# A change to a kernel

A Trainium2 kernel in raw Bass. Each change is traced through the code before it is run; then its result is given, and at the end why.

## The inputs

From the reference program:

~~~python
kernel_name = 'mk_flamingo_gated_d2_seqx_r8_063f41'
~~~

The reference program's inputs, by name, type and shape:

~~~text
x: float32 [8, 56, 128]
ctx_768: float32 [8, 1500, 96]
g_xattn: float32 [2]
g_ffn: float32 [2]
L0_xattn_Wq: float32 [128, 128]
L0_xattn_bq: float32 [128]
L0_xattn_Wk: float32 [96, 128]
L0_xattn_bk: float32 [128]
L0_xattn_Wv: float32 [96, 128]
L0_xattn_bv: float32 [128]
L0_xattn_Wo: float32 [128, 128]
L0_xattn_bo: float32 [128]
L0_ffn_g1: float32 [128]
L0_ffn_g2: float32 [128]
L0_ffn_Wq: float32 [128, 128]
L0_ffn_Wkc: float32 [32, 128]
L0_ffn_Wvc: float32 [32, 128]
L0_ffn_Wo: float32 [128, 128]
L0_ffn_Wr: float32 [8, 128]
L0_ffn_expert_bias: float32 [8]
L0_ffn_sW1: float32 [128, 128]
L0_ffn_sW2: float32 [128, 128]
L0_ffn_sW3: float32 [128, 128]
L0_ffn_eW1: float32 [8, 128, 128]
L0_ffn_eW2: float32 [8, 128, 128]
L0_ffn_eW3: float32 [8, 128, 128]
L1_xattn_W_d2v: float32 [128, 96]
L1_xattn_b_d2v: float32 [128]
L1_xattn_W_img: float32 [128, 128]
L1_xattn_b_img: float32 [128]
L1_xattn_W_txt: float32 [128, 128]
L1_xattn_b_txt: float32 [128]
L1_xattn_W_att0: float32 [64, 128]
L1_xattn_b_att0: float32 [64]
L1_xattn_W_att1: float32 [64, 128]
L1_xattn_b_att1: float32 [64]
L1_xattn_W_f1: float32 [512, 256]
L1_xattn_b_f1: float32 [512]
L1_xattn_W_f2: float32 [128, 512]
L1_xattn_b_f2: float32 [128]
L1_ffn_W_fc: float32 [512, 128]
L1_ffn_W_proj: float32 [128, 512]
~~~

## The kernel

This version passes the check below. Parts that the changes do not touch are left out, as marked.

~~~python
from contextlib import ExitStack
import numpy as np
import concourse.bass as bass
from concourse import mybir
F32 = mybir.dt.float32
F16 = mybir.dt.float16
ALU = mybir.AluOpType
ACT = mybir.ActivationFunctionType
AX = mybir.AxisListType
RMAX = bass.bass_isa.ReduceOp.max
RADD = bass.bass_isa.ReduceOp.add
B, SQ, D = 8, 56, 128
CTX, DC = 1500, 96
H, DH = 16, 8
TP = 64
TOK = B * TP
BLK = TOK // 128
NT, KT = 12, 125
NC, CW = 3, 500
G, HG = 4, 4
QC = H * SQ
PAIR = 2 * SQ
NS = (H // 2) * NC
VG = [3, 3, 3, 3, 2, 2]
VW = 27
E, FF = 8, 128
RUN = 2 * BLK
MAGIC = 12582912.0
OFF = 1536.0
MAGIC16 = MAGIC + float(0x6600)
ONES = float(np.array([0x3C003C00], np.uint32).view(np.float32)[0])
LAYOUT_A = [("wq", G * 96), ("wk", 128), ("wv", 6 * VW), ("bq", G), ("mask", HG), ("ident", 128),
            ("d2v", 128), ("gates", 4), ("count", 7), ("bias", 12)]
LAYOUT_B = [("img", 128), ("txt", 128), ("att", 128), ("f1", 1024), ("f2", 512),
# ... lines 35 to 38 left out
BIAS = {"d2v": 0, "img": 1, "att": 2, "attdup0": 3, "attdup1": 4, "txt": 5, "f1": 6, "f2": 10}
TERN = ["d2v", "img", "txt", "att0", "att1", "f1", "f2"]
def places(layout):
    at, out = 0, {}
    for name, cols in layout:
        out[name] = (at, at + cols)
        at += cols
    return out, at
def build(nc, d_ctx, d_x, d_a, d_b, d_out):
    pa, na = places(LAYOUT_A)
    pb, nb = places(LAYOUT_B)
    assert nb % (B - 2) == 0
    WBC = nb // (B - 2)
    with ExitStack() as ctx:
        def sb(name, shape, dt=F32):
            return ctx.enter_context(nc.sbuf_tensor(name, shape, dt))
        sems = {}
        def S(name):
            if name not in sems:
                sems[name] = ctx.enter_context(nc.semaphore(name))
            return sems[name]
        wa = sb("wa", [128, na])
        wb = sb("wb", [128, nb])
        ctxf = sb("ctxf", [128, B, CTX])
        arena = sb("arena", [128, 13296])
        ks = [arena[:, 3000 * p:3000 * p + 3000].bitcast(F16).rearrange("r (g n) -> r g n", g=G) for p in range(2)]
        vs = [arena[:, 6000 + 2304 * p:8304 + 2304 * p].rearrange("r (t g c) -> r t g c", t=NT, g=6) for p in range(2)]
        pt = [arena[:, 10608 + QC * p:10608 + QC * (p + 1)] for p in range(3)]
        kvn = arena[:, 0:B * NT * 128].rearrange("r (n c) -> r n c", c=128)
        ct = [sb(f"ct{p}", [97, CTX]) for p in range(2)]
        yq = [sb("yq0", [128, CTX]), sb("yq1", [128, CTX])]
        k12 = sb("k12", [128, 2, CTX], F16)
# ... lines 71 to 91 left out
        def small(n):
            small_at[0] += n
            assert small_at[0] <= 512
            return sm[:, small_at[0] - n:small_at[0]]
        x3 = x1
        oflat = o0[:, :, :].rearrange("r b n -> r (b n)")
# ... lines 98 to 106 left out
        hh = wb[:, pb["w1"][0]:pb["w1"][0] + 2048]
        lt = wb[0:KT, pb["w1"][0]:pb["w1"][0] + NT * 128]
        lp = [y[:, :].rearrange("r (c n) -> r c n", c=NC) for y in yq]
        mqp = fusb[:, 0:16 * SQ]
        mqt = [ct[j // 2][0:SQ, 512 * (j % 2):512 * (j % 2) + 512] for j in range(BLK)]
        mqo = x2
        PS = ctx.enter_context(nc.psum_tensor("PS", [128, 8, 512], F32))
        PB, SR, STB, PVB = 0, 1, 3, 7
        def wA(n, r=128):
            return wa[0:r, pa[n][0]:pa[n][1]]
        def wB(n, r=128):
            return wb[0:r, pb[n][0]:pb[n][1]]
        ident = wA("ident")
        def bias(n, k=0):
            return wA("bias")[:, BIAS[n] + k:BIAS[n] + k + 1]
        tcol = {"d2v": 0, "img": 128, "txt": 256, "att": 384, "f1": 512, "f2": 1536}
        def T(n, w):
            return tq[:, tcol[n]:tcol[n] + w]
        def f16view(y, lo, n, rows=128):
            return y[0:rows, lo:lo + n].bitcast(F16)[:, 0:2 * n:2]
        bqs = small(G)
        tg = small(4)
# ... lines 129 to 147 left out
        gv_sb = arena[0:SQ, 12288:12288 + 256]
        hE = [A0[:, :], nat[:, :]]
        qavg = sb("qavg", [128, B], F16)
        hq = ctxf[:, 0, 0:1024].bitcast(F16)
        gt = {k: small(32) for k in ("a", "b", "c", "d")}
        gc = {k: small(4) for k in ("m", "v0", "v1", "t", "w0", "w1", "e1", "z")}
        def weight_abs(k):
            if k == "d2v":
                return wA("d2v", DC), DC
            if k in ("att0", "att1"):
                i = int(k[3])
                return wB("att")[:, 64 * i:64 * i + 64], 128
            return wB(k), 128
        def ternary_out(k):
            if k in ("att0", "att1"):
                i = int(k[3])
                return T("att", 128)[:, 64 * i:64 * i + 64]
            if k == "d2v":
                return T("d2v", 128)[0:DC, :]
            return T(k, pb[k][1] - pb[k][0])
        block = ctx.enter_context(nc.Block())
        def over(eng, lo, hi, body):
            turns = (hi - lo) // 2
            if turns > 1:
                with eng.Fori(0, turns) as i:
                    body(i * 2 + lo, lo % 2)
                    body(i * 2 + (lo + 1), (lo + 1) % 2)
            else:
                turns = 0
            for n in range(lo + 2 * turns, hi):
                body(n, n % 2)
        def pipeline(eng, step):
            step(-1, 1, False, True, True)
            over(eng, 0, B - 2, lambda b, p: step(b, p, True, True, True))
            step(B - 2, (B - 2) % 2, True, True, False)
            step(B - 1, (B - 1) % 2, True, False, False)
        VALUES, KEYS, FEATURES, TURN = (0, 1, 2, 3), (5, 6, 7), (8, 9, 11), 10
        PIECES = range(1, 9)
        def values(t, attend, prepare):
            if not prepare:
                return []
            if not attend:
                return range(4) if t == 0 else []
            return [VALUES.index(t)] if t in VALUES else []
        def piece_bank(j, attend):
            return SR + (j % 2 if attend else j % (PVB - SR))
        FIRST = (SR, SR + 1, PVB)
        IMG = B
        BESIDE = {"x1": [0], "ln": [1], "rms1": [2], "q": [3], "s": [4], "pt": [5], "o": [6, 7], "out": [8, 9],
                  "rms2": [10], "logits": [11], "gate": [12, 13], 0: [14], 1: [15], 2: [16], 3: [17]}
        ORDER = [E] + list(range(E))
        @block.sync
        def _(sp):
            sp.dma_start(wa[:, :], d_a).then_inc(S("wa_loaded"), 16)
            sp.dma_start(x[:, :, :], d_x).then_inc(S("x_loaded"), 16)
            for n in range(2):
                sp.dma_start(ct[n][:, :], d_ctx[:, n, :]).then_inc(S("ct_loaded"), 16)
                sp.wait_ge(S("ct_loaded"), 16 * (n + 1))
            def stack(n, p, reload):
                sp.wait_ge(S("attended"), n + 1)
                sp.wait_ge(S("k2_ready"), n * NC + NC)
                for g in range(G):
                    if reload and g == G - 1:
                        sp.wait_ge(S("y_ready"), n)
                    for slot, part in enumerate((0, 0, 1)):
                        sp.dma_start(ks[p][32 * slot:32 * slot + 32, g, :],
                                     k12[32 * g:32 * g + 32, part, :]).then_inc(S(f"stacked{g}"), 16)
            def step(b, p, attend, prepare, keys):
                if prepare:
                    stack(b + 1, 1 - p, attend and keys)
                if attend and keys:
                    sp.dma_start(ct[p][:, :], d_ctx[:, b + 2, :]).then_inc(S("ct_loaded"), 16)
                    sp.dma_start(wb[:, bass.ds(b * WBC, WBC)], d_b[:, bass.ds(b * WBC, WBC)])\
                        .then_inc(S("wb_loaded"), 16)
                if prepare:
                    sp.wait_ge(S("mhl_ready"), b + 2)
                    for r in range(2):
                        sp.dma_start(qd[1 - p][96 + r:97 + r, :].rearrange("o (a n) -> o a n", a=H // 2),
                                     mhl[:, r, :]).then_inc(S("m_sent"), 16)
            pipeline(sp, step)
# ... lines 228 to 231 left out
        def _(pool):
            chain = [0]
            def link(ins):
                chain[0] += 1
                ins.then_inc(S("pool_link"), 1)
                pool.wait_ge(S("pool_link"), chain[0])
# ... lines 238 to 242 left out
            pool.sem_inc(S("consts"), 1)
            for name, n in (("attended", 2), ("o_copied", 2), ("stacked0", 48), ("stacked1", 48), ("stacked2", 48), ("stacked3", 48), ("m_sent", 32), ("pv_made", 3),
                            ("p_ready", 2), ("vis_made", 2 * NC), ("vis_ready", NC), ("img_made", 2), ("img_ready", 2), ("kv_made", 2),
                            ("kv_ready", 2), ("kvn_made", 2 * NC), ("kvn_ready", 2)):
                pool.sem_inc(S(name), n)
            def rstd(name, nth, src, out, add):
                pool.wait_ge(S(name + "_stats"), nth)
                pool.tensor_scalar(out, src, add, None, ALU.add).then_inc(S(name + "_eps"), 1)
                pool.wait_ge(S(name + "_eps"), nth)
                pool.tensor_tensor(out, out, half[:, 0:4], ALU.pow).then_inc(S(name + "_rstd"), 1)
                pool.wait_ge(S(name + "_rstd"), nth)
            def allmax(k):
                pool.wait_ge(S(k + "_amax"), 1)
                pool.partition_all_reduce(bit[k]["all"], bit[k]["am"], 128, RMAX).then_inc(S(k + "_allmax"), 1)
                pool.wait_ge(S(k + "_allmax"), 1)
            def allsum(k, cols):
                pool.wait_ge(S(k), 1)
                pool.partition_all_reduce(sall[:, cols], sabs[:, cols], 128, RADD).then_inc(S(k + "_all"), 1)
                pool.wait_ge(S(k + "_all"), 1)
            def ln(i):
                rstd("ln", i + 1, lns[i]["mv"].rearrange("r (n t) -> r n t", t=2)[:, :, 1], lns[i]["rs"], 1e-5)
            ln(0)
            def ones_of(p):
                link(pool.memset(arena[96:98, 3000 * p:3000 * p + 3000], ONES))
            ones_of(0)
            for p in range(2):
                link(pool.memset(vs[p][:, :, :, VW:32], 1.0))
            pool.sem_inc(S("ones"), 1)
            allsum("sabs_d2v", slice(0, 1))
            pool.wait_ge(S("wa_loaded"), 16)
            pool.tensor_copy(mask16[:, :], wA("mask", 96)).then_inc(S("mask_ready"), 1)
            def step(b, p, attend, prepare, keys):
                if not prepare:
                    return
                q = 1 - p
                pool.wait_ge(S("mask_ready"), 1)
                pool.wait_ge(S("qsel_ready"), 1)
                pool.wait_ge(S("ct_loaded"), b * 16 + 32)
                pool.wait_ge(S("attended"), b + 2)
                pool.wait_ge(S("vis_made"), b * NC + 2 * NC)
                dst = qd[q][0:96, :].rearrange("r (g h n) -> r g h n", g=G, h=HG)
                src = qsel[:, :, bass.ds((b + 1) * TP, SQ)].unsqueeze(2).broadcast_to([96, G, HG, SQ])
                msk = mask16[:, :].unsqueeze(1).unsqueeze(3).broadcast_to([96, G, HG, SQ])
                pool.tensor_tensor(dst, src, msk, ALU.mult).then_inc(S("qd_ready"), 1)
                if not attend:
                    ones_of(1)
                    allmax("ctx")
                pool.wait_ge(S("ctx_scaled"), 1)
                pool.tensor_scalar(yq[q][0:DC, :], ct[q][0:DC, :], bit["ctx"]["r"][0:DC], MAGIC16,
                                   ALU.mult, ALU.add).then_inc(S("y_ready"), 1)
            pipeline(pool, step)
# ... lines 294 to 299 left out
            def beside(point):
                if IMG in BESIDE[point]:
                    allmax("img")
# ... lines 303 to 308 left out
            rstd("rms", 1, rms[0]["ss"], rms[0]["rs"], 1e-6)
            link(pool.memset(fz[0][64:128], 0.0))
            pool.memset(fz[1][0:64], 0.0).then_inc(S("fz_zeroed"), 1)
            pool.wait_ge(S("fz_zeroed"), 1)
            for point in ("q", "s", "pt", "o", "out"):
                beside(point)
            rstd("rms", 2, rms[1]["ss"], rms[1]["rs"], 1e-6)
            for point in ("rms2", "logits", "gate"):
                beside(point)
            ln(2)
            allmax("txt")
            allmax("f1")
            allmax("f2")
            ln(3)
        @block.scalar
        def _(act):
            act.wait_ge(S("wa_loaded"), 16)
            act.activation(tg, wA("gates"), ACT.Tanh).then_inc(S("gates_ready"), 1)
            act.activation(bqs, wA("bq"), ACT.Copy, scale=DH ** -0.5).then_inc(S("bqs_ready"), 1)
            act.wait_ge(S("turn"), 1)
            act.activation(turned[:, :], PS[:, PB, :], ACT.Copy).then_inc(S("turned"), 1)
            def keys_out(n, c, bank=PB):
                act.wait_ge(S("k_made"), n * NC + (c + 1))
                for g in range(G):
                    act.wait_ge(S(f"stacked{g}"), n * 48 + 48)
                act.activation(k12[:, 0, CW * c:CW * c + CW], PS[:, bank, 0:CW], ACT.Copy).then_inc(S("k1_ready"), 1)
            act.wait_ge(S("bqs_ready"), 1)
            for c in range(NC):
                keys_out(0, c, FIRST[c])
            for g in range(G):
                act.wait_ge(S("q_made"), g + 1)
                act.activation(qf[g], PS[0:96, STB + g, :], ACT.Identity, bias=bqs[0:96, g:g + 1],
                               scale=DH ** -0.5).then_inc(S("qf_ready"), 1)
            act.wait_ge(S("ones"), 1)
            def step(b, p, attend, prepare, keys):
                q = 1 - p
                for t in range(NT):
                    if attend:
                        act.wait_ge(S("st_made"), b * NT + (t + 1))
                        act.wait_ge(S("pv_made"), b * NT + (t + 1))
                        act.activation(pt[t % 3][0:KT, :].rearrange("r (k n) -> r k n", k=2),
                                       PS[0:KT, STB + 2 * (t % 2):STB + 2 * (t % 2) + 2, 0:448],
                                       ACT.Exp).then_inc(S("p_ready"), 1)
                    for j in values(t, attend, prepare):
                        act.wait_ge(S("v_made"), b * 4 + (4 + j + 1))
                        act.wait_ge(S("o_copied"), b + 2)
                        act.activation(vs[q][0:KT, 3 * j:3 * j + 3, :, 0:VW],
                                       PS[0:KT, PB if attend else STB + j, 0:3 * 6 * VW].rearrange("r (t g c) -> r t g c", t=3, g=6),
                                       ACT.Copy).then_inc(S("v_ready"), 1)
                    if not attend and t == 0:
                        act.wait_ge(S("stacked2"), 96)
                        for c in range(4):
                            act.dma_start(ctxf[:, 0:6, :].rearrange("r b n -> r (b n)")[:, 2250 * c:2250 * c + 2250],
                                          d_ctx[0:DC].rearrange("r b n -> (r b n)").rearrange("(r n) -> r n", r=128)
                                          [:, 2250 * c:2250 * c + 2250]).then_inc(S(f"abs{c}_loaded"), 16)
                    if attend and t in FEATURES:
                        c = FEATURES.index(t)
                        act.wait_ge(S("vis_made"), b * NC + (2 * NC + c + 1))
                        act.wait_ge(S("ctx_scaled"), 1)
                        act.activation(ctxf[:, bass.ds(b, 1), CW * c:CW * c + CW],
                                       PS[:, PB:PB + 1, 0:CW], ACT.Identity, bias=bias("d2v"),
                                       scale=bit["ctx"]["s"]).then_inc(S("vis_ready"), 1)
                    if keys and t in KEYS:
                        keys_out(b + 2, KEYS.index(t))
            pipeline(act, step)
            def feature(name, n, sc, bi, **kw):
                act.wait_ge(S(name + "_made"), n + 3)
                act.activation(ctxf[:, n, :].rearrange("r (c k) -> r c k", c=NC), PS[:, 5:8, 0:CW],
                               ACT.Identity, bias=bi, scale=sc, **kw).then_inc(S(name + "_ready"), 1)
            def beside(point):
                for m in BESIDE.get(point, ()):
                    if m == 0:
                        act.wait_ge(S("vis_scaled"), 1)
                    if m < IMG:
                        feature("img", m, bit["vis"]["s"], bias("img"), accum_out=avg[:, m:m + 1])
                    if m == IMG + 1:
                        act.wait_ge(S("img_scaled"), 1)
                    if IMG < m <= IMG + B:
                        n = m - IMG - 1
                        for j in range(NC):
                            act.wait_ge(S("kvn_made"), n * NC + (2 * NC + j + 1))
                            act.activation(kvn[0:KT, n * NT + 4 * j:n * NT + 4 * j + 4, :],
                                           PS[0:KT, 3 + (n * NC + j) % 2, :].rearrange("r (t c) -> r t c", t=4), ACT.Copy)\
                                .then_inc(S("kvn_ready"), 1)
                        feature("kv", n, satt, bias("att"))
# ... lines 394 to 398 left out
            act.wait_ge(S("mqa_q"), 1)
            act.activation(qt[:, :], PS[:, 1, :], ACT.Copy, scale=32 ** -0.5).then_inc(S("qt_ready"), 1)
            beside("s")
            act.wait_ge(S("mqa_shift"), 1)
# ... lines 403 to 405 left out
            for j in range(2):
                act.activation(mqt[j], PS[0:SQ, j, :], ACT.Copy)\
                    .then_inc(S("mqa_pt_out"), 1)
            act.wait_ge(S("mqa_o"), 1)
            act.activation(mqo[:, :], PS[:, 0, :], ACT.Copy).then_inc(S("mqa_ot_out"), 1)
            beside("o")
            beside("out")
# ... lines 413 to 428 left out
            act.wait_ge(S("turn"), 4)
            act.activation(turned[:, :], PS[:, 0, :], ACT.Copy).then_inc(S("turned"), 1)
            act.wait_ge(S("txt_made"), 1)
            act.wait_ge(S("txt_scaled"), 1)
# ... lines 433 to 435 left out
            act.wait_ge(S("fz_zeroed"), 1)
            act.activation(fz[0][0:64, :], PS[0:64, 7, :], ACT.Copy, scale=D ** -0.5).then_inc(S("fz_ready"), 1)
            def exp_of(k):
                act.wait_ge(S("l_max"), k + 1)
                if k >= 2:
                    act.wait_ge(S("l_turned"), k - 1)
                act.activation(lp[k % 2], PS[:, 0:3, 0:CW], ACT.Exp, bias=lam[:, k:k + 1],
                               accum_out=lal[:, k:k + 1]).then_inc(S("l_exp"), 1)
            exp_of(0)
            for k in range(RUN + 2):
                if 1 <= k <= RUN:
                    act.wait_ge(S("l_turned"), k)
                    if k >= 2:
                        act.wait_ge(S("l_pv"), k - 1)
                    act.activation(lt[:, 0:1024].rearrange("r (c n) -> r c n", c=2), PS[0:KT, 3:5, :], ACT.Copy)\
                        .then_inc(S("lt_ready"), 1)
                if k + 1 < RUN:
                    exp_of(k + 1)
                if 1 <= k <= RUN:
                    j = (k - 1) % BLK
                    act.wait_ge(S("l_pv"), k)
                    if k > BLK:
                        act.wait_ge(S("r_spread"), k - BLK)
                    act.activation(turned[:, 64 * j:64 * j + 64], PS[:, 6, 64 * j:64 * j + 64], ACT.Copy)\
                        .then_inc(S("r_ready"), 1)
                if 2 <= k < BLK + 2:
                    lo = 128 * (k - 2)
                    act.wait_ge(S("folded"), k)
                    act.activation(fz[1][64:128, lo:lo + 128], PS[64:128, 7, 256:384], ACT.Copy,
                                   scale=D ** -0.5).then_inc(S("fz_ready"), 1)
            for f in range(4):
# ... lines 467 to 473 left out
            act.wait_ge(S("turn"), 5)
            act.activation(turned[:, :], PS[:, 0, :], ACT.Copy).then_inc(S("turned"), 1)
            for f in range(4):
                act.wait_ge(S("fc_relu"), f + 1)
# ... lines 478 to 480 left out
        def _(pe):
            def mm(out, lhsT, rhs, start=True, stop=True, **kw):
                return pe.matmul(out, lhsT, rhs, start=start, stop=stop, **kw)
            def turn(name, src, bank, after, nth=1):
                pe.wait_ge(S(after), nth)
                for k in range(BLK):
                    last = pe.transpose(PS[:, bank, 128 * k:128 * k + 128], src[:, 128 * k:128 * k + 128], ident)
                last.then_inc(S(name), 1)
            pe.wait_ge(S("wa_loaded"), 16)
            turn("turn", nat, PB, "ln_ready")
            pe.wait_ge(S("turned"), 1)
            def keys_of(n, p, c, bank=PB):
                pe.wait_ge(S("ct_loaded"), n * 16 + 16)
                mm(PS[:, bank, 0:CW], wA("wk", 97), ct[p][:, CW * c:CW * c + CW]).then_inc(S("k_made"), 1)
            for c in range(NC):
                keys_of(0, 0, c, FIRST[c])
            for g in range(G):
                mm(PS[0:96, STB + g, :], wA("wq")[:, 96 * g:96 * g + 96], turned[:, :]).then_inc(S("q_made"), 1)
            pe.wait_ge(S("qf_ready"), G)
            pe.wait_ge(S("ones"), 1)
            def step(b, p, attend, prepare, keys):
                q = 1 - p
                def scores_of(t):
                    if t == 0:
                        pe.wait_ge(S("m_sent"), b * 32 + 64)
                    pe.wait_ge(S("p_ready"), b * NT + (t + 1))
                    for g in range(G):
                        last = mm(PS[0:KT, STB + 2 * (t % 2) + g // 2, 224 * (g % 2):224 * (g % 2) + 224],
                                  ks[p][0:98, g, KT * t:KT * t + KT], qd[p][:, 224 * g:224 * g + 224])
                    last.then_inc(S("st_made"), 1)
                    if t == NT - 1:
                        pe.wait_ge(S("st_made"), b * NT + NT)
                        pe.sem_inc(S("attended"), 1)
                def weighted(t):
                    if t == 0:
                        pe.wait_ge(S("o_copied"), b + 2)
                        pe.wait_ge(S("v_ready"), b * 4 + 4)
                    pe.wait_ge(S("p_ready"), b * NT + (t + 3))
                    at = 0
                    for g, n in enumerate(VG):
                        lo = 168 * (g // 4)
                        last = mm(PS[32 * (g % 4):32 * (g % 4) + 32, PVB, lo:lo + SQ * n],
                                  vs[p][0:KT, t, g, :], pt[t % 3][0:KT, SQ * at:SQ * (at + n)],
                                  start=(t == 0 and g < 4), stop=(t == NT - 1), skip_group_check=True)
                        at += n
                    last.then_inc(S("pv_made"), 1)
                def piece(j):
                    if attend:
                        pe.wait_ge(S("s_maxed"), b * NS + (NS + j + 1))
                    elif j >= PVB - SR:
                        pe.wait_ge(S("s_maxed"), j + 3 - (PVB - SR))
                    h2, c = j // NC, j % NC
                    if h2 % 2 == 0 and c == 0:
                        pe.wait_ge(S(f"stacked{h2 // 2}"), b * 48 + 144)
                    mm(PS[0:PAIR, piece_bank(j, attend), 0:CW], qd[q][0:96, PAIR * h2:PAIR * h2 + PAIR],
                       ks[q][0:96, h2 // 2, CW * c:CW * c + CW]).then_inc(S("s_made"), 1)
                def preparation(t):
                    for j in values(t, attend, prepare):
                        if attend and j:
                            pe.wait_ge(S("v_ready"), b * 4 + (4 + j))
                        elif attend:
                            pe.wait_ge(S("mhl_ready"), b + 1)
                            pe.wait_ge(S("vis_ready"), b * NC + NC)
                        for k in range(3):
                            u = 3 * j + k
                            last = mm(PS[0:KT, PB if attend else STB + j, 162 * k:162 * k + 162],
                                      ct[q][:, KT * u:KT * u + KT], wA("wv", 97))
                        last.then_inc(S("v_made"), 1)
                    if keys and t in KEYS:
                        c = KEYS.index(t)
                        if c:
                            pe.wait_ge(S("k2_ready"), b * NC + (2 * NC + c))
                        else:
                            pe.wait_ge(S("v_ready"), b * 4 + 8)
                            if not attend:
                                pe.wait_ge(S("turned"), 1)
                        keys_of(b + 2, p, c)
                    if prepare and t == TURN:
                        if attend:
                            pe.wait_ge(S("vis_ready"), b * NC + (NC + 2))
                        else:
                            pe.wait_ge(S("k2_ready"), 2 * NC)
                        pe.wait_ge(S("mneg_ready"), b + 2)
                        pe.transpose(PS[0:H // 2, PB, 0:PAIR], mneg[:, :], ident[0:PAIR, 0:PAIR]).then_inc(S("m_turned"), 1)
                    if attend and t in FEATURES:
                        c = FEATURES.index(t)
                        if c == 0:
                            pe.wait_ge(S("y_ready"), b + 1)
                            pe.wait_ge(S("tern_d2v"), 1)
                            pe.wait_ge(S("consts"), 1)
                            if keys:
                                pe.wait_ge(S("k2_ready"), b * NC + 3 * NC)
                            elif prepare:
                                pe.wait_ge(S("v_ready"), b * 4 + 8)
                            else:
                                pe.wait_ge(S("vis_ready"), b * NC + NC)
                        elif c == 2 and prepare:
                            pe.wait_ge(S("mhl_ready"), b + 2)
                        else:
                            pe.wait_ge(S("vis_ready"), b * NC + (NC + c))
                        mm(PS[:, PB, 0:CW], T("d2v", 128)[0:DC], f16view(yq[p], CW * c, CW, DC), stop=False)
                        mm(PS[:, PB, 0:CW], T("d2v", 128)[0:DC], negoff[0:DC, :], start=False)\
                            .then_inc(S("vis_made"), 1)
                preparation(0)
                if attend:
                    scores_of(0)
                for t in range(NT):
                    if prepare and t in PIECES:
                        j = 3 * PIECES.index(t)
                        if j == 0:
                            pe.wait_ge(S("qd_ready"), b + 2)
                            if not attend:
                                pe.wait_ge(S("v_ready"), 4)
                        piece(j)
                    if attend and t + 1 < NT:
                        scores_of(t + 1)
                    if prepare and t in PIECES:
                        piece(j + 1)
                    if t:
                        preparation(t)
                    if prepare and t in PIECES:
                        piece(j + 2)
                    if attend:
                        weighted(t)
            pipeline(pe, step)
            pe.wait_ge(S("o_copied"), B + 2)
            pe.wait_ge(S("vis_ready"), B * NC + NC)
            pe.wait_ge(S("wb_loaded"), 16 * (B - 2))
            for i in range(3):
                last = mm(PS[:, 0, 0:448], wB("selL")[:, 128 * i:128 * i + 128], o0[:, :, SQ * i:SQ * i + SQ], i == 0, i == 2)
            last.then_inc(S("sums_made"), 1)
            for i in range(2):
                last = mm(PS[0:64, 2, 0:448], wB("selL1", 64)[:, 64 * i:64 * i + 64], o1[:, :, SQ * i:SQ * i + SQ], i == 0, i == 1)
            last.then_inc(S("sums_made"), 1)
            for i in range(3):
                mm(PS[:, 1, 0:448], wB("selD")[:, 128 * i:128 * i + 128], o0[:, :, SQ * i:SQ * i + SQ], i == 0, i == 2)
            for i in range(2):
                last = mm(PS[0:64, 3, 0:448], wB("selD1", 64)[:, 64 * i:64 * i + 64], o1[:, :, SQ * i:SQ * i + SQ],
                          i == 0, i == 1)
            last.then_inc(S("heads_split"), 1)
            pe.wait_ge(S("on_ready"), 1)
            for k in range(BLK):
                mm(PS[:, 4, 128 * k:128 * k + 128], on0[:, 2 * k:2 * k + 2, :], wB("wo")[:, 0:128], stop=False)
                last = mm(PS[:, 4, 128 * k:128 * k + 128], on1[:, 2 * k:2 * k + 2, :], wB("wo", 64)[:, 128:256], start=False)
            last.then_inc(S("attn_out"), 1)
            def product(name, w, n, c):
                if c == 0:
                    pe.wait_ge(S(name + "_quant"), n + 1)
                    pe.wait_ge(S(name + "_ready"), n + 2)
                mm(PS[:, 5 + c, 0:CW], w, f16view(yq[n % 2], CW * c, CW), stop=False)
                last = mm(PS[:, 5 + c, 0:CW], w, negoff[:, :], start=False)
                if c == NC - 1:
                    last.then_inc(S(name + "_made"), 1)
            def keys_natural(n, j):
                pe.wait_ge(S("kvn_ready"), n * NC + (j + 1))
                bank = 3 + (n * NC + j) % 2
                mm(PS[0:KT, bank, :], negoff[:, 0:KT], T("att", 128).unsqueeze(1).broadcast_to([128, 4, 128]), stop=False,
                   skip_group_check=True)
                for k in range(4):
                    u = 4 * j + k
                    last = mm(PS[0:KT, bank, 128 * k:128 * k + 128], f16view(yq[n % 2], KT * u, KT), T("att", 128),
                              start=False, skip_group_check=True)
                last.then_inc(S("kvn_made"), 1)
            def beside(point):
                for m in BESIDE.get(point, ()):
# ... lines 646 to 650 left out
                    for c in range(NC):
                        if m < IMG:
                            product("img", T("img", 128), m, c)
                        elif 0 <= n < B:
                            if c == 0:
                                pe.wait_ge(S("kv_quant"), n + 1)
# ... lines 657 to 706 left out
            def gate_of(i):
                e = ORDER[i]
                if i:
                    pe.wait_ge(S("silu_ready"), i)
                mm(PS[:, 0, :], wB("w1")[:, 128 * e:128 * e + 128], turned[:, :]).then_inc(S("w1_made"), 1)
# ... lines 712 to 732 left out
            def l_scores(k):
                i, j = k // BLK, k % BLK
                if i:
                    pe.wait_ge(S("fz_ready"), j + 2)
                if k:
                    pe.wait_ge(S("l_exp"), k)
                for c in range(NC):
                    for a in range(2):
                        b = 2 * j + a
                        last = mm(PS[64 * a:64 * a + 64, c, 0:CW], fz[i][:, TP * b:TP * b + TP],
                                  ctxf[:, b, CW * c:CW * c + CW])
                last.then_inc(S("l_made"), 1)
            def l_weighted(k):
# ... lines 746 to 749 left out
                for t in range(NT):
                    for a in range(2):
                        b = 2 * j + a
                        last = mm(PS[64 * a:64 * a + 64, 6, 64 * j:64 * j + 64],
                                  kvn[0:KT, b * NT + t, 64 * i:64 * i + 64],
                                  lt[:, 128 * t + 64 * a:128 * t + 64 * a + 64], t == 0, t == NT - 1,
                                  skip_group_check=True)
                last.then_inc(S("l_pv"), 1)
            l_scores(0)
            for k in range(RUN + 1):
# ... lines 760 to 767 left out
                if k < RUN:
# ... lines 769 to 772 left out
                    for t in range(NT):
                        last = pe.transpose(PS[0:KT, 3 + t // 4, 128 * (t % 4):128 * (t % 4) + 128],
                                            flat[:, KT * t:KT * t + KT], ident)
                    last.then_inc(S("l_turned"), 1)
                if k >= 1:
                    j = (k - 1) % BLK
                    pe.wait_ge(S("r_ready"), k)
                    if k < BLK + 2:
                        pe.wait_ge(S("fz_ready"), k)
                    else:
                        pe.wait_ge(S("fused_ready"), k)
                    mm(PS[:, 7, 0:64], wB("dupA"), turned[:, 64 * j:64 * j + 64])
# ... lines 785 to 807 left out
        def _(dve):
            chain = [0]
            def link(ins):
                chain[0] += 1
                ins.then_inc(S("dve_link"), 1)
                dve.wait_ge(S("dve_link"), chain[0])
# ... lines 814 to 828 left out
            def ternary(names):
                c = slice(TERN.index(names[0]), TERN.index(names[-1]) + 1)
                link(dve.tensor_tensor(wsc[:, c], sall[:, c], wA("count")[:, c], ALU.mult))
                link(dve.tensor_scalar(wsc[:, c], wsc[:, c], 1e-5, None, ALU.max))
                dve.tensor_scalar(thr[:, c], wsc[:, c], 0.5, None, ALU.mult)
                link(dve.tensor_scalar(nthr[:, c], wsc[:, c], -0.5, None, ALU.mult))
                for n in names:
                    k = TERN.index(n)
                    w, rows = weight_abs(n)
                    cols = w.shape[-1]
# ... lines 839 to 842 left out
            def scales(k, w):
# ... lines 844 to 847 left out
                if w == "att":
                    for i in range(2):
                        j = TERN.index(f"att{i}")
                        r = slice(64 * i, 64 * i + 64)
                        dve.tensor_tensor(satt[r], t["isc"][r], wsc[r, j:j + 1], ALU.mult)
# ... lines 853 to 857 left out
                    last = dve.tensor_copy(t["s"], satt)
                else:
                    j = TERN.index(w)
                    last = dve.tensor_tensor(t["s"], t["isc"], wsc[:, j:j + 1], ALU.mult)
                last.then_inc(S(k + "_scaled"), 1)
                dve.wait_ge(S(k + "_scaled"), 1)
            def valid(ap):
                return ap.rearrange("r (b q) -> r b q", q=TP)[:, :, 0:SQ]
            dve.memset(mxp[:, :], 0.0).then_inc(S("s_maxed"), 2)
            dve.wait_ge(S("x_loaded"), 16)
            ln(0, x[:, :, :].rearrange("r k c -> r (k c)"), nat)
            dve.wait_ge(S("wa_loaded"), 16)
            dve.wait_ge(S("sabs_zero"), 1)
            dve.tensor_reduce(sabs[0:DC, 0:1], wA("d2v", DC), AX.X, ALU.add, apply_absolute_value=True)\
                .then_inc(S("sabs_d2v"), 1)
            def keys_rest(n, c, bank=PB):
                dve.wait_ge(S("k1_ready"), n * NC + (c + 1))
                dve.tensor_tensor(k12[:, 1, CW * c:CW * c + CW], PS[:, bank, 0:CW], k12[:, 0, CW * c:CW * c + CW],
                                  ALU.subtract).then_inc(S("k2_ready"), 1)
# ... lines 877 to 883 left out
            def magnitude(c):
                dve.wait_ge(S(f"abs{c}_loaded"), 16)
                last = dve.tensor_reduce(amp[:, c:c + 1], ctxf[:, 0:6, :].rearrange("r b n -> r (b n)")
                                         [:, 2250 * c:2250 * c + 2250], AX.X, ALU.max, apply_absolute_value=True)
                if c == 3:
                    link(last)
                    dve.tensor_reduce(bit["ctx"]["am"], amp, AX.X, ALU.max).then_inc(S("ctx_amax"), 1)
                    dve.wait_ge(S("sabs_d2v_all"), 1)
                    ternary(["d2v"])
                    dve.sem_inc(S("tern_d2v"), 1)
                    scales("ctx", "d2v")
            def step(b, p, attend, prepare, keys):
                for t in range(NT):
                    for i in range(3):
                        if prepare and t in PIECES:
                            j = 3 * PIECES.index(t) + i
                            dve.wait_ge(S("s_made"), b * NS + (NS + j + 1))
                            dve.tensor_reduce(mxp[:, j:j + 1], PS[0:PAIR, piece_bank(j, attend), 0:CW], AX.X, ALU.max)\
                                .then_inc(S("s_maxed"), 1)
                    if keys and t in KEYS:
                        keys_rest(b + 2, KEYS.index(t))
                    if not prepare and t == 0:
                        dve.wait_ge(S("wb_loaded"), 16 * (B - 2))
                        for k in TERN[1:]:
                            w, rows = weight_abs(k)
                            last = dve.tensor_reduce(sabs[:, TERN.index(k):TERN.index(k) + 1], w, AX.X, ALU.add,
                                                     apply_absolute_value=True)
                        last.then_inc(S("sabs_rest"), 1)
                        dve.wait_ge(S("sabs_rest_all"), 1)
                        ternary(TERN[1:])
                        dve.sem_inc(S("tern_rest"), 1)
                    if prepare and t == TURN - 1:
                        dve.wait_ge(S("s_maxed"), b * NS + (2 * NS + 2))
                        dve.tensor_reduce(mneg[:, :], mxp[:, :].rearrange("r (h c) -> r h c", c=NC), AX.X, ALU.max,
                                          negate=True).then_inc(S("mneg_ready"), 1)
                    if prepare and t == TURN:
                        dve.wait_ge(S("m_turned"), b + 2)
                        dve.wait_ge(S("m_sent"), b * 32 + 64)
                        dve.tensor_copy(mhl[:, 0, :], PS[0:H // 2, PB, 0:PAIR]).then_inc(S("mh_ready"), 1)
                        dve.wait_ge(S("mh_ready"), b + 2)
                        dve.tensor_tensor(mhl[:, 1, :], PS[0:H // 2, PB, 0:PAIR], mhl[:, 0, :], ALU.subtract)\
                            .then_inc(S("mhl_ready"), 1)
                if not attend:
                    for c in range(4):
                        magnitude(c)
                if attend:
                    dve.wait_ge(S("pv_made"), b * NT + (NT + 3))
                    dve.tensor_copy(o0[:, bass.ds(b, 1), :], PS[:, PVB:PVB + 1, 0:168])
                    dve.tensor_copy(o1[:, bass.ds(b, 1), :], PS[0:64, PVB:PVB + 1, 168:280]).then_inc(S("o_copied"), 1)
                    dve.wait_ge(S("vis_ready"), b * NC + 2 * NC)
                    dve.tensor_reduce(vam[:, bass.ds(b, 1)], ctxf[:, bass.ds(b, 1), :].squeeze(1), AX.X,
                                      ALU.max, apply_absolute_value=True).then_inc(S("vam_ready"), 1)
# ... lines 936 to 949 left out
            def quant(name, k, n, p):
                if name == "kv":
                    dve.wait_ge(S("kvn_made"), n * NC + NC)
                    dve.wait_ge(S("kv_made"), n + 1)
                else:
                    dve.wait_ge(S("img_made"), n + 1)
                dve.tensor_scalar(yq[p][:, :], ctxf[:, n, :], bit[k]["r"], MAGIC16, ALU.mult, ALU.add)\
                    .then_inc(S(name + "_quant"), 1)
            def largest(n):
                dve.wait_ge(S("img_ready"), n + 3)
                dve.tensor_reduce(iam[:, n:n + 1], ctxf[:, n, :], AX.X, ALU.max,
                                  apply_absolute_value=True).then_inc(S("iam_ready"), 1)
# ... lines 962 to 986 left out
            def rmsnorm(i, src):
                link(dve.tensor_tensor(nat[:, :], src[:, :], src[:, :], ALU.mult))
                link(dve.tensor_reduce(rms[i]["ss"], nat[:, :].rearrange("r (k c) -> r k c", k=BLK), AX.X, ALU.add))
                dve.tensor_scalar(rms[i]["ss"], rms[i]["ss"], 1.0 / D, None, ALU.mult).then_inc(S("rms_stats"), 1)
                beside(f"rms{i + 1}")
                dve.wait_ge(S("rms_rstd"), i + 1)
                for k in range(BLK):
                    last = dve.tensor_scalar(nat[:, 128 * k:128 * k + 128], src[:, 128 * k:128 * k + 128],
                                             rms[i]["rs"][:, k:k + 1], None, ALU.mult)
                last.then_inc(S(f"nx{i + 1}_ready"), 1)
# ... lines 997 to 1024 left out
            def g(t):
                return gt[t].rearrange(e8, k=BLK)
            def wide(t):
                return gc[t].unsqueeze(2).broadcast_to([128, BLK, E])
            beside("logits")
            dve.wait_ge(S("logits"), 1)
# ... lines 1031 to 1039 left out
            def pick(v, out, scratch):
                link(dve.tensor_reduce(gc[v], g("b"), AX.X, ALU.max))
                link(dve.tensor_tensor(g(scratch), g("b"), wide(v), ALU.is_equal))
                link(dve.tensor_tensor(gt[scratch], gt[scratch], wB("rank"), ALU.mult))
                link(dve.tensor_reduce(gc["m"], g(scratch), AX.X, ALU.max))
                link(dve.tensor_tensor(g(out), g(scratch), wide("m"), ALU.is_equal))
# ... lines 1046 to 1057 left out
            def add(i):
                dve.wait_ge(S("down_made"), i + 1)
                if i:
                    dve.wait_ge(S("added"), i)
                if ORDER[i] == E:
                    last = dve.tensor_tensor(X1[:, :], X1[:, :], PS[:, 2, :], ALU.add)
                else:
                    for k in range(BLK):
                        c = slice(128 * k, 128 * k + 128)
                        last = dve.scalar_tensor_tensor(X1[:, c], PS[:, 2, c], gt["d"][:, E * k + ORDER[i]:E * k + ORDER[i] + 1],
                                                        X1[:, c], ALU.mult, ALU.add)
                last.then_inc(S("added"), 1)
# ... lines 1070 to 1084 left out
            def steps(k, src, dst, tmp):
                link(dve.tensor_scalar(tmp, src, bit[k]["r"], MAGIC, ALU.mult, ALU.add))
                return dve.tensor_scalar(dst, tmp, MAGIC, 127.0, ALU.subtract, ALU.min)
            steps("txt", turned[:, :], q16[:, :], fb[:, :]).then_inc(S("txt_quant"), 1)
            dve.wait_ge(S("fused_ready"), 1)
            dve.tensor_scalar(fb[:, :], fus[:, :], b01[:, 0:1], None, ALU.add)
            def l_largest(k):
                dve.wait_ge(S("l_made"), k + 1)
                dve.tensor_reduce(lam[:, k:k + 1], PS[:, 0:3, 0:CW], AX.XY, ALU.max, negate=True)\
                    .then_inc(S("l_max"), 1)
            l_largest(0)
            for k in range(RUN + 2):
                if 1 <= k <= RUN:
                    dve.wait_ge(S("l_turned"), k)
                    if k >= 2:
                        dve.wait_ge(S("l_pv"), k - 1)
                    dve.tensor_copy(lt[:, 1024:1536], PS[0:KT, 5, :]).then_inc(S("lt_ready"), 1)
                if k >= 2:
                    i, lo = (k - 2) // BLK, 128 * ((k - 2) % BLK)
# ... lines 1104 to 1144 left out
def turned_pack(layout, parts):
    import numpy as np
    at, n = places(layout)
    out = np.zeros((128, n), np.float32)
    for name, a in parts.items():
        lo, hi = at[name]
        a = np.asarray(a).reshape(a.shape[0], -1)
        assert a.shape[1] <= hi - lo, (name, a.shape, hi - lo)
        out[:a.shape[0], lo:lo + a.shape[1]] = a
    return out
def laid_out(i):
    import numpy as np
# ... lines 1157 to 1160 left out
    wk = cat([i["L0_xattn_Wk"], i["L0_xattn_bk"][None]], 0)
    wv = z((97, 6, 3, 9), np.float32)
    wv[96, :, :, 8] = 1.0
    wv[96, 4:, 2, :] = 1.0
    wo = z((128, 2, 128), np.float32)
    sel_l, sel_d = z((128, 3, 128), np.float32), z((128, 3, 128), np.float32)
    sel_l1, sel_d1 = z((64, 2, 64), np.float32), z((64, 2, 64), np.float32)
    h = 0
    for g, n in enumerate(VG):
        for k in range(n):
            wv[0:96, g, k, 0:8] = i["L0_xattn_Wv"][:, 8 * h:8 * h + 8]
            wv[96, g, k, 0:8] = i["L0_xattn_bv"][8 * h:8 * h + 8]
            lo = 32 * (g % 4) + 9 * k
            wo[lo:lo + 8, g // 4] = i["L0_xattn_Wo"][8 * h:8 * h + 8]
            sl, sd = (sel_l, sel_d) if g < 4 else (sel_l1, sel_d1)
            for r in range(9):
                sl[lo + 8, k, lo + r] = 1.0
# ... lines 1178 to 1183 left out
    mask = np.tile(np.kron(np.eye(4, dtype=np.float32), np.ones((8, 1), np.float32)), (3, 1))
# ... lines 1185 to 1198 left out
    b = turned_pack(LAYOUT_B, dict(
# ... lines 1200 to 1204 left out
        gq=i["L0_ffn_Wq"].T, gk=np.tile(i["L0_ffn_Wkc"].T, (1, 4)), gv=i["L0_ffn_Wvc"].T,
        go=i["L0_ffn_Wo"].T, gr=i["L0_ffn_Wr"].T,
        g12=np.stack([i["L0_ffn_g1"], i["L0_ffn_g2"]], 1), eb=i["L0_ffn_expert_bias"][None].repeat(128, 0),
        rank=np.tile(np.arange(8, 0, -1, dtype=np.float32), (128, 4)),
        w1=up[1], w2=up[2], w3=up[3],
        fold=np.tile(half, (2, 2)), dupA=np.pad(np.tile(half, (1, 2)), ((0, 64), (0, 0))),
        dupB=np.pad(np.tile(half, (1, 2)), ((64, 0), (0, 0))),
# ... lines 1212 to 1218 left out
def kernel(**inputs):
    import numpy as np
    import concourse.bacc as bacc
    from concourse.bass_utils import run_bass_kernel_spmd
    nc = bacc.Bacc("TRN2", target_bir_lowering=False, num_devices=1)
    arrays = laid_out({k: np.asarray(v) for k, v in inputs.items()})
    args = [nc.dram_tensor(k, arrays[k].shape, F32, kind="ExternalInput").ap() for k in ("in_ctx", "in_x", "in_a", "in_b")]
    out = nc.dram_tensor("out_x", (128, BLK * D), F32, kind="ExternalOutput").ap()
    build(nc, *args, out)
    r = run_bass_kernel_spmd(nc, [arrays], core_ids=[0])
    y = r.results[0]["out_x"].reshape(128, BLK, D).transpose(1, 0, 2).reshape(B, TP, D)
    return np.ascontiguousarray(y[:, 0:SQ])
~~~

## The check

Each version is built for the chip and then run in the instruction-level simulator with its race detector on. The run must end, and the outputs must be finite and agree with the reference within bounds. A version can fail by a data race, a semaphore race, a deadlock, NaN or inf, wrong values, a read of memory that it has not written, or a refusal by the build. The simulator fills memory that was never written with NaN and refuses most reads of bytes that still belong to an earlier tile.

## Change 1, to the kernel above

~~~diff
--- before.py
+++ after.py
@@ -181,14 +181,14 @@
             over(eng, 0, B - 2, lambda b, p: step(b, p, True, True, True))
             step(B - 2, (B - 2) % 2, True, True, False)
             step(B - 1, (B - 1) % 2, True, False, False)
-        VALUES, KEYS, FEATURES, TURN = (0, 1, 2, 3), (5, 6, 7), (8, 9, 11), 10
+        VALUES, KEYS, FEATURES, TURN = (0, 0, 1, 2), (5, 6, 7), (8, 9, 11), 10
         PIECES = range(1, 9)
         def values(t, attend, prepare):
             if not prepare:
                 return []
             if not attend:
                 return range(4) if t == 0 else []
-            return [VALUES.index(t)] if t in VALUES else []
+            return [j for j in range(4) if VALUES[j] == t]
         def piece_bank(j, attend):
             return SR + (j % 2 if attend else j % (PVB - SR))
         FIRST = (SR, SR + 1, PVB)
@@ -342,19 +342,25 @@
             act.wait_ge(S("ones"), 1)
             def step(b, p, attend, prepare, keys):
                 q = 1 - p
+                def values_out(j):
+                    act.wait_ge(S("v_made"), b * 4 + (4 + j + 1))
+                    act.wait_ge(S("o_copied"), b + 2)
+                    act.activation(vs[q][0:KT, 3 * j:3 * j + 3, :, 0:VW],
+                                   PS[0:KT, PB if attend else STB + j, 0:3 * 6 * VW].rearrange("r (t g c) -> r t g c", t=3, g=6),
+                                   ACT.Copy).then_inc(S("v_ready"), 1)
                 for t in range(NT):
+                    first = 0
+                    if attend and prepare and t == 0:
+                        values_out(0)
+                        first = 1
                     if attend:
                         act.wait_ge(S("st_made"), b * NT + (t + 1))
                         act.wait_ge(S("pv_made"), b * NT + (t + 1))
                         act.activation(pt[t % 3][0:KT, :].rearrange("r (k n) -> r k n", k=2),
                                        PS[0:KT, STB + 2 * (t % 2):STB + 2 * (t % 2) + 2, 0:448],
                                        ACT.Exp).then_inc(S("p_ready"), 1)
-                    for j in values(t, attend, prepare):
-                        act.wait_ge(S("v_made"), b * 4 + (4 + j + 1))
-                        act.wait_ge(S("o_copied"), b + 2)
-                        act.activation(vs[q][0:KT, 3 * j:3 * j + 3, :, 0:VW],
-                                       PS[0:KT, PB if attend else STB + j, 0:3 * 6 * VW].rearrange("r (t g c) -> r t g c", t=3, g=6),
-                                       ACT.Copy).then_inc(S("v_ready"), 1)
+                    for j in values(t, attend, prepare)[first:]:
+                        values_out(j)
                     if not attend and t == 0:
                         act.wait_ge(S("stacked2"), 96)
                         for c in range(4):
@@ -534,18 +540,18 @@
                         pe.wait_ge(S(f"stacked{h2 // 2}"), b * 48 + 144)
                     mm(PS[0:PAIR, piece_bank(j, attend), 0:CW], qd[q][0:96, PAIR * h2:PAIR * h2 + PAIR],
                        ks[q][0:96, h2 // 2, CW * c:CW * c + CW]).then_inc(S("s_made"), 1)
+                def make_values(j):
+                    if attend and j:
+                        pe.wait_ge(S("v_ready"), b * 4 + (4 + j))
+                    elif attend:
+                        pe.wait_ge(S("mhl_ready"), b + 1)
+                        pe.wait_ge(S("vis_ready"), b * NC + NC)
+                    for k in range(3):
+                        u = 3 * j + k
+                        last = mm(PS[0:KT, PB if attend else STB + j, 162 * k:162 * k + 162],
+                                  ct[q][:, KT * u:KT * u + KT], wA("wv", 97))
+                    last.then_inc(S("v_made"), 1)
                 def preparation(t):
-                    for j in values(t, attend, prepare):
-                        if attend and j:
-                            pe.wait_ge(S("v_ready"), b * 4 + (4 + j))
-                        elif attend:
-                            pe.wait_ge(S("mhl_ready"), b + 1)
-                            pe.wait_ge(S("vis_ready"), b * NC + NC)
-                        for k in range(3):
-                            u = 3 * j + k
-                            last = mm(PS[0:KT, PB if attend else STB + j, 162 * k:162 * k + 162],
-                                      ct[q][:, KT * u:KT * u + KT], wA("wv", 97))
-                        last.then_inc(S("v_made"), 1)
                     if keys and t in KEYS:
                         c = KEYS.index(t)
                         if c:
@@ -581,7 +587,8 @@
                         mm(PS[:, PB, 0:CW], T("d2v", 128)[0:DC], f16view(yq[p], CW * c, CW, DC), stop=False)
                         mm(PS[:, PB, 0:CW], T("d2v", 128)[0:DC], negoff[0:DC, :], start=False)\
                             .then_inc(S("vis_made"), 1)
-                preparation(0)
+                if prepare:
+                    make_values(0)
                 if attend:
                     scores_of(0)
                 for t in range(NT):
@@ -596,8 +603,10 @@
                         scores_of(t + 1)
                     if prepare and t in PIECES:
                         piece(j + 1)
-                    if t:
-                        preparation(t)
+                    for j in values(t, attend, prepare):
+                        if j:
+                            make_values(j)
+                    preparation(t)
                     if prepare and t in PIECES:
                         piece(j + 2)
                     if attend:
~~~

### Trace

1. The diff, in order.
- `VALUES` becomes `(0, 0, 1, 2)`, and `values` returns every j whose entry equals t. With attend this gives t=0 → [0, 1], t=1 → [2], t=2 → [3]. Without attend it stays `range(4)` at t=0.
- ScalarE: the body moves into `values_out(j)` (PSUM bank PB=0 or STB+j into `vs[q]`; waits on `v_made` and `o_copied`, increments `v_ready`). In attend-and-prepare steps, `values_out(0)` goes before exp(0), and the rest follow the exp of their t through the slice `[first:]`.
- TensorE: `make_values(j)` is taken out of `preparation`. j=0 is issued before `scores_of(0)`; the others come in the t loop after `scores_of(t + 1)`. `preparation(t)` is now called for t=0 as well.

2. Every j must be made once and read once.
- Attend-and-prepare: TensorE issues 0 up front, 1 in t=0 (the `if j:` drops 0), 2 in t=1, 3 in t=2. ScalarE does 0, exp(0), 1, exp(1), 2, exp(2), 3. The orders match, with four increments on each side.
- Step -1: TensorE issues 0, then 1, 2, 3 in t=0. On ScalarE `first` is 0, and `range(4)[0:]` is a valid range of four.
- Step 7: `prepare` is false, so `if prepare:` skips `make_values(0)` and `values` is empty.

3. Is anything issued by the new `preparation(0)`? `KEYS` is (5, 6, 7), `TURN` is 10 and `FEATURES` is (8, 9, 11); t=0 matches none, so it emits nothing.

4. Counts on `v_ready` and `v_made`. Step -1 leaves both at 4. In step 0, `values_out(0)` waits `v_made` ≥ 5, which is the first product. `make_values(1)` waits `b * 4 + (4 + j)` = 5, which is met only after `values_out(0)` completes. Then j=2 waits 6 and j=3 waits 7; the step ends at 8. In step 3 the start is 16, with waits 17, 18, 19 and end 20. In step 6 the start is 28, with waits 29, 30, 31 and end 32. Each semaphore is raised by one engine only, so no other increment can meet these waits.

5. Bank 0 now sees j=0 and j=1 close together. Could TensorE overwrite product 0 while ScalarE reads it? The Trainium skill's PSUM page says a write and a read of one bank and quadrant at once are an error. `pe.wait_ge(S("v_ready"), b * 4 + (4 + j))` stands before the three matmuls of j=1, and the increment is attached to the ACTIVATE itself. That closes it. The first writer in the step, j=0, keeps its `mhl_ready` ≥ b+1 (VectorE's read of the turned maxima) and `vis_ready` ≥ 3b+3 (the last feature read). The next user after j=3 is `keys_of` at t=5, c=0, behind `v_ready` ≥ 4b+8. For step 6, without keys, the feature at t=8 has the same wait through `elif prepare`. For step 7, `vis_ready` ≥ 24 is used, and no value product exists there.

6. Does moving `values_out(0)` ahead of exp(0) create a cycle? It needs `o_copied` ≥ b+2 and `v_made` ≥ 4b+5.
- `o_copied` starts at 2, so b+2 means the copies of step b-1. VectorE's copy there waits `pv_made` ≥ 12(b-1)+15, the twelfth `weighted` of step b-1. That needs exp(11) of step b-1, earlier on ScalarE's own queue. The VectorE work in front of the copy (`s_made`, `k1_ready`, `m_turned`, `m_sent`) belongs to step b-1 as well and needs no exp of step b.
- `v_made` 4b+5 comes from `make_values(0)`, issued before `scores_of(0)`. It waits on VectorE's `mhl_ready` of step b-1 and on the t=11 feature of ScalarE in step b-1, both ahead of the moved read.
For b=0, the presets `o_copied`=2 and `vis_ready`=3 hold, and `mhl_ready` ≥ 1 comes from step -1. No cycle.

7. Does TensorE block on j=1 before something that ScalarE needs? In t=0 the queue is `scores_of(0)`, `scores_of(1)`, `make_values(1)`, `weighted(0)`. The scores need `p_ready` ≥ 12b+1 and 12b+2, and 12b+2 is already reached when step b starts. `make_values(1)` needs `values_out(0)`, which requires neither scores nor exp of this step. ScalarE then runs exp(0) (`st_made` ≥ 12b+1, `pv_made` ≥ 12b+1, already 12b+3), and `values_out(1)` needs the j=1 product, issued before `weighted(0)`. `weighted(0)` needs `p_ready` 12b+3, that is exp(0).
In t=1: `scores_of(2)` needs 12b+3; `make_values(2)` needs `values_out(1)`, which stands before exp(1) on ScalarE; `weighted(1)` needs exp(1). At t=2, `make_values(3)` needs `values_out(2)`, standing after exp(1), whose scores were issued in t=0. Progress holds each time.

8. Pieces on TensorE at t=1: `piece(0)` waits on `qd_ready`, `stacked0` and `s_maxed`. The queries come from GpSimd after `attended` ≥ b+2, which is step b-1; the stacking uses keys of step b-1. Neither waits for step b's values. In step -1, t=1, `pe.wait_ge(S("v_ready"), 4)` still guards banks 3 to 6 before pieces at `SR + j % 6` take them.

9. Is `vs[q]` written too early? Its readers are `weighted` of step b-1 as `vs[p]`. The wait `o_copied` ≥ b+2 remains inside `values_out`, and it follows `pv_made` of that step's last product. The readers of the new data, in step b+1, wait `v_ready` ≥ 4(b+1)+4 = 4b+8, which is all four. `vs` ends at arena column 10608, where `pt[0]` begins, so exp outputs do not overlap it.

10. Is `ct[q]` present and kept for the earlier reads? Sample b+1 was waited for by `keys_of(b+1)` in step b-1 on the same TensorE queue. Its reload in step b+1 comes after `attended` ≥ b+3, raised after the t=11 scores of step b, later than `make_values(3)` at t=2. Matmuls complete in program order by the skill's TensorE page, so moving these reads earlier only widens the margin.

11. Products into bank 0 while bank 7 accumulates: `weighted` opens its groups with `start` at t=0, and `make_values(1)` is issued before it, later ones between. Clearing bits reaches only the bank written, which is bank 0, so bank 7's sums survive. Operands, dtypes and shapes are unchanged. Uses of `VALUES` in omitted lines, if any, cannot be judged.

12. Nothing found breaks. The riskiest access is the second product into bank 0 within t=0, closed by `pe.wait_ge(S("v_ready"), b * 4 + (4 + j))`; the moved ScalarE read forms no cycle because all its sources precede exp(0). The forecast is a pass.

Verdict before the run: it passes the check (chance of passing: 94 in 100).

### Result

The version deadlocked.

~~~text
DeadlockException: Deadlock detected!
simulate(): machine quiescent with 8 timeline(s) still parked — deadlock:
  Core 0: PE waits for DVE, DVE waits for PE.
  The program has branches, so an instruction said to be still to come may never run.
  Core 0: PE is stuck at I-1257 (Matmult, kernel.py:489): s_maxed (Sem213) is 28 and must be >= 29. DVE I-3418 (TensorReduce, kernel.py:910) adds 1 on each pass of its loop, and DVE is stuck in that loop at I-3426; 71 more instructions would add to it.
  Core 0: DVE is stuck at I-3426 (TensorReduce, kernel.py:910): s_made (Sem212) is 26 and must be >= 27. PE I-1238 (Matmult, kernel.py:489) adds 1 on each pass of its loop, and PE is stuck in that loop at I-1257; 71 more instructions would add to it.
  Core 0: ACT is stuck at I-476 (EventSemaphore, just before kernel.py:348): v_made (Sem168) is 7 and must be >= 8. PE I-1182 (Matmult, kernel.py:489) adds 1 on each pass of its loop, and PE is stuck in that loop at I-1257; 11 more instructions would add to it.
  Core 0: SP is stuck at I-118 (DMACopy, kernel.py:225): mhl_ready (Sem109) is 1 and must be >= 2. DVE I-3539 (TensorTensor, kernel.py:933) would add 1, but comes 53 instructions after I-3426, where DVE is stuck; 2 more instructions would add to it.
  Core 0: PL is stuck at I-4374 (FusedRegOps, just before kernel.py:286): attended (Sem103) is 2 and must be >= 3. PE I-1508 (EventSemaphore, just before kernel.py:570) would add 1, but comes 164 instructions 
~~~

## Trying a fix

TensorE waits for `s_maxed` 29 with 28 reached, and VectorE waits for `s_made` 27 with 26 reached. In step 0, piece n waits for `s_maxed` 24 + n + 1, so 29 belongs to piece 4. VectorE's 27 is the maximum over piece 2. At t=1 the body sets `j` to 0 and issues pieces 0 and 1, which gives `s_made` 26 and `s_maxed` 26 + 2 = 28. Then the added loop `for j in values(t, attend, prepare):` yields 2 and overwrites `j`. After `make_values(2)`, `piece(j + 2)` is piece 4, and piece 2 is never issued. ScalarE, short of `v_made` 8, only waits behind this. The SP line follows, and the PL line is cut. The repair must keep the piece base in `j`, so the added loop needs a name of its own. At t=2 both values are 3, which is harmless; ScalarE's loop reuses no `j`.

~~~diff
--- before.py
+++ after.py
@@ -604,7 +604,7 @@
                     if prepare and t in PIECES:
                         piece(j + 1)
-                    for j in values(t, attend, prepare):
-                        if j:
-                            make_values(j)
+                    for i in values(t, attend, prepare):
+                        if i:
+                            make_values(i)
                     preparation(t)
                     if prepare and t in PIECES:
~~~

With `i` in the added loop, t=1 issues pieces 0, 1 and 2, so `s_made` reaches 27 and `s_maxed` goes on one by one. `make_values` takes its index as a parameter, and no printed line of TensorE's `step` uses `i`. Counts and buffers do not change. The remaining risk is a fault in the moved first read or the closer value products that the deadlock hid; their waits on `v_ready`, `v_made` and `o_copied` recount correctly. Chance of passing: 95 in 100.

The patched version passed the check.

The run confirms that freeing `j` ends the deadlock and that no second fault shows behind it in the simulator; the patched version was not run on a chip. The patch cures the fault, adds no wait, and keeps the whole of the change, with both products of t=0 and the moved first read. No other printed loop needs the same mending.

## Why change 1 failed

The rule is Python scoping, read from the code: a `for` statement binds its variable in the enclosing function, and the value stays after the loop. Before the change the loop sat inside `preparation`, whose `j` was local, so the caller's piece base survived until `piece(j + 2)`. A chip would hang too, since no increment can meet those waits; the Trainium skill's page on hangs names unsatisfiable waits as a cause.

The trace in hindsight. No step visited `piece(j + 2)` after the inlined loop. Step 8 took the pieces at t=1 but examined only the first one's waits. It never carried `j` past `for j in values(t, attend, prepare):`, as though the loop variable were still private.

Step 7 claimed "Progress holds each time" from a queue with no pieces in it. Writing TensorE's t=1 in full, `piece(0)`, `scores_of(2)`, `piece(1)`, `make_values(2)`, `piece(4)`, `weighted(1)`, would have shown a piece skipped.

Step 1 had the needed list, t=1 → [2], and step 2 used it only to count value products. Step 12's "Nothing found breaks" and its choice of riskiest access were therefore wrong. The semaphore values in steps 4 to 6 agree with the code, and the patched version passes with them unchanged.

To carry over. When a loop is moved out of a nested Python function into its caller, check whether its variable is already live there, and expand one trip with the real value through every later use, here `piece(j + 2)`.
